# A change to a kernel

A Trainium2 kernel in Tile for eight cores. Each change is traced through the code before it is run; then its result is given, and at the end why.

## The inputs

From the reference program:

~~~python
kernel_name = 'mk_sandwich_d1_jaxref_r4_64e541'
~~~

The reference program's inputs, by name, type and shape, before any split over the cores:

~~~text
L0_attn_x: bfloat16 [2, 2048, 256]
L0_attn_Wq: bfloat16 [256, 256]
L0_attn_Wk: bfloat16 [256, 256]
L0_attn_Wv: bfloat16 [256, 256]
L0_attn_Wo: bfloat16 [256, 256]
L0_attn_q_norm_w: bfloat16 [16]
L0_attn_k_norm_w: bfloat16 [16]
L0_ffn_w1_w: bfloat16 [1024, 256]
L0_ffn_w1_s: bfloat16 [1024]
L0_ffn_w2_w: bfloat16 [1024, 256]
L0_ffn_w2_s: bfloat16 [1024]
L0_ffn_h1_w: bfloat16 [1024, 1024]
L0_ffn_h1_s: bfloat16 [1024]
L0_ffn_h2_w: bfloat16 [1024, 1024]
L0_ffn_h2_s: bfloat16 [1024]
L0_ffn_w3_w: bfloat16 [256, 1024]
L0_ffn_w3_s: bfloat16 [256]
~~~

## The kernel

This version passes the check below.

~~~python
import contextlib
import functools
import numpy as np
import ml_dtypes
import concourse.bass as bass
import concourse.tile as tile
from concourse import mybir
from concourse.libnrt import (
    TRN2_NUM_CORES_PER_NODE,
    PhysicalAddress,
    get_dma_mask_from_physical,
    logical_to_physical_core_id,
)
from concourse.kernels.custom_comms.subchip_allgather import CoreProgram, Write, plan as quad_plan
ACT = mybir.ActivationFunctionType
ALU = mybir.AluOpType
F32 = mybir.dt.float32
BF16 = mybir.dt.bfloat16
T, D, H, HD = 2048, 256, 16, 16
NCH = 4
WCUT = (1536, 1280)
HID = 1024
ALL8 = ("core_a", "core_b", "hbm")
GROUPS = [list(range(8))]
def input_shard_spec():
    return {
        "L0_attn_x": ("core_a", None, None),
        "L0_ffn_w1_w": (ALL8, None),
        "L0_ffn_w1_s": (ALL8,),
        "L0_ffn_w2_w": (ALL8, None),
        "L0_ffn_w2_s": (ALL8,),
        "L0_ffn_h1_w": (ALL8, None),
        "L0_ffn_h1_s": (ALL8,),
        "L0_ffn_h2_w": (ALL8, None),
        "L0_ffn_h2_s": (ALL8,),
        "L0_ffn_w3_w": (None, ALL8),
    }
@functools.cache
def chip_plan():
    node = TRN2_NUM_CORES_PER_NODE
    phys = [logical_to_physical_core_id(lg, 0, trn_type="TRN2") for lg in range(node)]
    progs = {}
    for lg, ps in enumerate(phys):
        first = lg - lg % 8
        masks = [(pd, get_dma_mask_from_physical(ps, pd)) for pd in phys[first : first + 8]]
        taken, writes = 0, {}
        for pd, mask in sorted(masks, key=lambda m: bin(m[1]).count("1")):
            mine = [e for e in range(16) if (mask & ~taken) >> e & 1][:2]
            assert len(mine) == 2
            engines = sum(1 << e for e in mine)
            taken |= engines
            writes[pd] = Write(pd, engines)
        progs[ps] = CoreProgram(ps, lg % 8, tuple(writes[pd] for pd, _ in masks))
    return tuple(progs[ph] for ph in range(node))
def _tables():
    inv = 1.0 / 10000.0 ** (np.arange(0, HD, 2, dtype=np.float32) / HD)
    fr = np.outer(np.arange(T, dtype=np.float32), inv).astype(np.float32)
    c, s = np.cos(fr), np.sin(fr)
    cos = np.concatenate([c, c], 1)
    sin = np.concatenate([-s, s], 1)
    cs = np.stack([cos, sin], 1)
    cs = cs.reshape(4, 4, 4, 32, 2, HD).transpose(2, 1, 3, 0, 4, 5)
    cs = cs.reshape(4, 128, NCH * 2 * HD)
    key = np.arange(128)[None, None, :]
    q = np.arange(32)[None, :, None] + 32 * np.arange(4)[:, None, None]
    m = np.where(key > q, -30000.0, 0.0)
    m = np.tile(m[:, None], (1, 4, 1, 1)).reshape(4, 128, 128)
    ident = np.eye(128)
    rep = np.tile(np.eye(32)[None, :, None, :], (4, 1, 4, 1)).reshape(128, 128)
    per_core = np.concatenate([cs, m], 2)
    rows = np.stack([cos, sin], 1).reshape(16, 128, 2 * HD).transpose(1, 0, 2).reshape(128, 512)
    return (
        per_core.astype(np.float32).astype(ml_dtypes.bfloat16),
        np.concatenate([ident, rep], 1).astype(ml_dtypes.bfloat16),
        rows.astype(np.float32).astype(ml_dtypes.bfloat16),
    )
def kernel(tc, ins, outs):
    nc = tc.nc
    x = ins["L0_attn_x"]
    out = outs[0]
    pc_np, id_np, rt_np = _tables()
    pc_dram = nc.inline_tensor(pc_np, name="per_core_tables")
    id_dram = nc.inline_tensor(id_np, name="ident_tables")
    rt_dram = nc.inline_tensor(rt_np, name="row_tables")
    ET = mybir.EngineType
    I32 = mybir.dt.int32
    pid = nc.sync.partition_id()
    r = nc.sync.snap(pid % 4)
    with tc.sbuf_pool(name="const", bufs=1) as const, tc.sbuf_pool(name="work", bufs=2) as work:
        nc.scalar.preload_act_table_set("natural_log_exp_and_others")
        nw = const.tile([128, 2, HD], BF16, name="nw")
        for n, w in enumerate(("q", "k")):
            nc.gpsimd.dma_start(
                out=nw[:, n, :], in_=ins[f"L0_attn_{w}_norm_w"][:].partition_broadcast(128)
            )
        xt = const.tile([128, NCH, D], BF16, name="xt")
        xv = x[0, :, :].rearrange("(j i r t) d -> r j i t d", j=4, i=4, r=4, t=32)
        tabs = const.tile([128, 128 + 128], BF16, name="tabs")
        idt = const.tile([128, 256], BF16, name="idt")
        nc.scalar.dma_start(out=idt[:], in_=id_dram[:, :])
        wqkv = const.tile([128, 2, 768], BF16, name="wqkv")
        for n, w in enumerate(("Wq", "Wk", "Wv")):
            nc.scalar.dma_start(
                out=wqkv[:, :, n * 256 : (n + 1) * 256],
                in_=ins["L0_attn_" + w][:, :].rearrange("(k p) o -> p k o", p=128),
            )
        for j in range(NCH):
            nc.sync.dma_start(
                out=xt[:, j, :],
                in_=xv[bass.ds(r, 1), j].rearrange("a i t d -> (a i) t d"),
            )
            if j == 0:
                nc.sync.dma_start(
                    out=tabs[:], in_=pc_dram[bass.ds(r, 1), :, :].rearrange("a p f -> (a p) f")
                )
        wo = const.tile([128, 2, 256], BF16, name="wo")
        wn = const.tile([128, 2816], BF16, name="wn")
        sc = const.tile([128, 6], BF16, name="sc")
        nc.sync.dma_start(out=wn[:, 0:256], in_=ins["L0_ffn_w1_w"][:, :])
        nc.sync.dma_start(out=wn[:, 256:512], in_=ins["L0_ffn_w2_w"][:, :])
        nc.sync.dma_start(out=wn[:, 512:1536], in_=ins["L0_ffn_h1_w"][:, :])
        nc.sync.dma_start(out=wn[:, 1536:2560], in_=ins["L0_ffn_h2_w"][:, :])
        nc.sync.dma_start(
            out=wn[:, 2560:2816].rearrange("p (k o) -> p k o", k=2),
            in_=ins["L0_ffn_w3_w"][:, :].rearrange("(k p) o -> p k o", p=128),
        )
        nc.sync.dma_start(out=wo[:], in_=ins["L0_attn_Wo"][:, :].rearrange("(k p) o -> p k o", p=128))
        for n, s in enumerate(("w1", "w2", "h1", "h2")):
            nc.gpsimd.dma_start(out=sc[:, n : n + 1], in_=ins[f"L0_ffn_{s}_s"][:].unsqueeze(1))
        nc.gpsimd.dma_start(out=sc[:, 4:6], in_=ins["L0_ffn_w3_s"][:].rearrange("(k p) -> p k", p=128))
        ident = idt[:, 0:128]
        irep = idt[:, 128:256].rearrange("p (g t) -> p g t", g=4)
        cs = tabs[:, 0:128].rearrange("p (j c d) -> p j c d", j=4, c=2)
        mk = tabs[:, 128:256]
        kr = [const.tile([128, 4, 4, 128], BF16, name=f"kr{j}") for j in range(NCH)]
        kt = [const.tile([128, 4, 4, 4, 32], BF16, name=f"kt{j}") for j in range(NCH)]
        vt = [const.tile([128, 4, H * 17], BF16, name=f"vt{j}") for j in range(NCH)]
        qt = const.tile([128, NCH, 4, 128], BF16, name="qt")
        snd = [const.tile([128, 512 + H * 17], BF16, name=f"snd{j}") for j in range(NCH)]
        qk = [const.tile([128, 2, H, 32], BF16, name=f"qk{j}") for j in range(NCH)]
        rope = const.tile([128, NCH, 2, 2, HD], BF16, name="rope")
        nws = const.tile([128, 2, HD], BF16, name="nws")
        wall = [const.tile([128, 8, n], BF16, name=f"wall{k}") for k, n in enumerate(WCUT)]
        wsnd = [const.tile([128, n], BF16, name=f"wsnd{k}") for k, n in enumerate(WCUT)]
        negm = const.tile([128, NCH, H], BF16, name="negm")
        x1 = const.tile([128, NCH, D], F32, name="x1")
        ao = const.tile([128, NCH, D], BF16, name="ao")
        yo = const.tile([128, NCH, D], BF16, name="yo")
        eps6 = const.tile([128, 1], F32, name="eps6")
        eps5 = const.tile([128, 1], F32, name="eps5")
        nc.vector.memset(eps6[:], 1e-6)
        nc.vector.memset(eps5[:], 1e-5)
        nc.vector.memset(negm[:], 0.0)
        for j in range(NCH):
            nc.vector.memset(kr[j][:], 0.0)
        for j in range(NCH):
            nc.gpsimd.memset(qk[j][:, :, :, 16:32], 0.0)
            nc.gpsimd.memset(qk[j][:, 1, :, 16:17], 1.0)
            nc.gpsimd.memset(snd[j][:, 512:].rearrange("p (h e) -> p h e", e=17)[:, :, 16:17], 1.0)
        flag = const.tile([128, 1], I32, name="flag")
        def norm_weights():
            nw2 = work.tile([128, 2, HD], F32, name="nw2")
            nmx = work.tile([128, 2], F32, name="nmx")
            nc.vector.tensor_mul(nw2[:], nw[:], nw[:])
            nc.vector.tensor_reduce(nmx[:], nw2[:], mybir.AxisListType.X, ALU.max)
            nc.vector.tensor_scalar(flag[:], nmx[:, 0:1], nmx[:, 1:2], 225.0, ALU.mult, ALU.is_gt)
            nc.vector.tensor_copy(nws[:, :, 0:8], nw[:, :, 8:16])
            nc.vector.tensor_copy(nws[:, :, 8:16], nw[:, :, 0:8])
            rope_tables(rope[:], cs, NCH)
        def rope_tables(dst, tab, rows):
            for c, w in enumerate((nw, nws)):
                nc.vector.tensor_mul(
                    dst[:, :, c],
                    tab[:, :, c, :].unsqueeze(2).to_broadcast([128, rows, 2, HD]),
                    w[:].unsqueeze(1).to_broadcast([128, rows, 2, HD]),
                )
        def rstd_of(dst, var, eps, scale=1.0):
            nc.scalar.activation(dst, var, ACT.Ln, bias=eps[:], scale=scale)
            nc.scalar.activation(dst, dst, ACT.Exp, scale=-0.5)
        def rstd_dve(var, n, scale, eps, tag):
            c = 0.703952253
            sv = 1.0 / (0.5 * c**3) ** 2
            v = work.tile([128, n], F32, name=f"v_{tag}")
            y = work.tile([128, n], F32, name=f"y_{tag}")
            a = work.tile([128, n], F32, name=f"a_{tag}")
            nc.vector.tensor_scalar(v[:], var, sv * scale, sv * eps, ALU.mult, ALU.add)
            nc.vector.tensor_scalar(
                y[:].bitcast(I32), v[:].bitcast(I32), -0.5, float(0x5F1FFFF9), ALU.mult, ALU.add
            )
            for k in (2.38924456, 3.0 / c**2):
                if n == 1:
                    nc.vector.scalar_tensor_tensor(a[:], y[:], v[:], y[:], ALU.mult, ALU.mult)
                else:
                    nc.vector.tensor_mul(a[:], y[:], y[:])
                    nc.vector.tensor_mul(a[:], a[:], v[:])
                nc.vector.scalar_tensor_tensor(y[:], a[:], k, y[:], ALU.subtract, ALU.mult)
            return y
        def ln(dst, src, tag, act=False):
            st = work.tile([128, 6], F32, name=f"st_{tag}")
            mv = work.tile([128, 2], F32, name=f"mv_{tag}")
            nc.vector.bn_stats(st[:], src)
            nc.vector.bn_aggr(mv[:], st[:])
            if act:
                y = work.tile([128, 1], F32, name=f"rs_{tag}")
                rstd_of(y[:], mv[:, 1:2], eps5)
            else:
                y = rstd_dve(mv[:, 1:2], 1, 1.0, 1e-5, tag)
            nc.vector.tensor_scalar(dst, src, mv[:, 0:1], y[:], ALU.subtract, ALU.mult)
        def head_rstd(uqk, act):
            u = uqk[:].rearrange("p n h d -> p (n h) d")
            sq = work.tile([128, 2 * H, HD], BF16, name="sq")
            if act:
                nc.scalar.activation(sq[:], u, ACT.Square)
            else:
                nc.vector.tensor_mul(sq[:], u, u)
            ss = work.tile([128, 2 * H], F32, name="ss")
            nc.vector.tensor_reduce(ss[:], sq[:], mybir.AxisListType.X, ALU.add)
            if act:
                rs = work.tile([128, 2 * H], F32, name="rsqk")
                rstd_of(rs[:], ss[:], eps6, scale=1.0 / HD)
            else:
                rs = rstd_dve(ss[:], 2 * H, 1.0 / HD, 1e-6, "qk")
            return rs
        def norm_rope(dst, uqk, rs, rp):
            u = uqk[:].rearrange("p n h d -> p (n h) d")
            un = work.tile([128, 2, H, HD], BF16, name="un")
            nc.vector.tensor_tensor(
                un[:].rearrange("p n h d -> p (n h) d"),
                u,
                rs[:].unsqueeze(2).to_broadcast([128, 2 * H, HD]),
                ALU.mult,
            )
            t1 = work.tile([128, 2, H, HD], BF16, name="t1")
            t2 = work.tile([128, 2, H, HD], BF16, name="t2")
            nc.vector.tensor_mul(t1[:], un[:], rp[:, 0].unsqueeze(2).to_broadcast([128, 2, H, HD]))
            for hf in range(2):
                o = slice(hf * 8, hf * 8 + 8)
                i = slice(8 - hf * 8, 16 - hf * 8)
                nc.vector.tensor_mul(
                    t2[:, :, :, o],
                    un[:, :, :, i],
                    rp[:, 1, :, o].unsqueeze(2).to_broadcast([128, 2, H, 8]),
                )
            nc.vector.tensor_add(dst[:, :, :, 0:16], t1[:], t2[:])
        def heads_transposed(tq, src):
            for g in range(4):
                nc.tensor.transpose(
                    tq[:, g, :], src[:, 4 * g : 4 * g + 4, :].rearrange("p h d -> p (h d)"), ident
                )
        qp = quad_plan(4, 0)
        xp = chip_plan()
        cc_kv, w_inc = {}, {}
        def to_dst(w, ap, sem):
            pa = PhysicalAddress.from_phys(w.dst)
            return bass.Dst(ap, rid=pa.rid, pnc=pa.pnc, write_sem=sem.sem)
        def send_kv(cc, chunks):
            for arm in tc.SwitchCoreId([ET.Pool], n=128):
                me = qp[arm.pa.phys]
                o = me.rank
                for n in chunks:
                    trs = []
                    for w in me.writes:
                        dst = lambda ap: to_dst(w, ap, cc.sems[n])
                        pieces = [
                            (
                                [snd[n][32 * hh : 32 * hh + 17, 0:512]],
                                [dst(kr[n][32 * hh : 32 * hh + 17, o, :, :].rearrange("p g t -> p (g t)"))],
                            )
                            for hh in range(4)
                        ]
                        for i in range(4):
                            pieces.append(
                                ([snd[n][32 * i : 32 * i + 32, 512:]], [dst(vt[n][32 * o : 32 * o + 32, i, :])])
                            )
                        trs.append(bass.RemoteDMATransfer(dma_engine_mask=w.engines, pieces=pieces))
                    cc.remote_dma_fused(trs)
        def send_w(cc, k):
            w_inc[k] = cc.remote_dma_broadcast_einops(
                wall[k][:], wsnd[k][:], remote_sem=cc.sems[NCH + k], repeat="R p f -> S p R f"
            )
        def wait_kv(cc, j):
            cc.wait_inc(cc.sems[j], 16, acquire=[kr[j][:], vt[j][:]])
            for g in range(4):
                nc.vector.tensor_copy(
                    kt[j][:, g].rearrange("p i o t -> p o i t"),
                    kr[j][:, :, g, :].rearrange("p o (i t) -> p o i t", i=4),
                )
        def wait_w(cc, k):
            cc.wait_inc(cc.sems[NCH + k], w_inc[k], acquire=[wall[k][:]])
        every = [const.tile([128, 2, 4, D], BF16, name=f"every{j}") for j in range(NCH)]
        def gather(j):
            with tc.collective(replica_groups=GROUPS, shared_outs=[every[j][:]], sems=1, stream=f"o{j}") as cc:
                for arm in tc.SwitchCoreId([ET.Pool], n=128):
                    me = xp[arm.pa.phys]
                    b, o = me.rank // 4, me.rank % 4
                    trs = []
                    for rank, w in enumerate(me.writes):
                        pa = PhysicalAddress.from_phys(w.dst)
                        dst = lambda ap: bass.Dst(ap, rid=pa.rid, pnc=pa.pnc, write_sem=cc.sems[0].sem)
                        if rank == 0:
                            pieces = [
                                (
                                    [yo[32 * i : 32 * i + 32, j, :]],
                                    [dst(every[j][32 * o : 32 * o + 32, b, i, :])],
                                )
                                for i in range(4)
                            ]
                        else:
                            pieces = [([yo[32 * o : 32 * o + 2, j, 0:16]], [dst(every[j][32 * o : 32 * o + 2, b, 0, 0:16])])]
                        trs.append(bass.RemoteDMATransfer(dma_engine_mask=w.engines, pieces=pieces))
                    cc.remote_dma_fused(trs)
                cc.wait_inc(cc.sems[0], 16, acquire=[every[j][:]])
            for b in range(2):
                (nc.scalar if b and j == 3 else nc.sync).dma_start(
                    out=out[b, :, :].rearrange("(j i p) d -> j p i d", j=4, i=4)[j], in_=every[j][:, b]
                )
        def row_maxima():
            unsafe = nc.values_load(
                flag[0:1, 0:1],
                engines=[ET.SP, ET.PE, ET.Activation, ET.DVE],
                min_val=0,
                max_val=1,
            )
            with (
                tc.sbuf_pool(name="mx", bufs=1) as mp,
                tc.If(unsafe > 0),
            ):
                rt = mp.tile([128, 16, 2, HD], BF16, name="rt")
                rr = mp.tile([128, 16, 2, 2, HD], BF16, name="rr")
                nc.sync.dma_start(out=rt[:].rearrange("p n c d -> p (n c d)"), in_=rt_dram[:, :])
                rope_tables(rr[:], rt[:], 16)
                ka = mp.tile([128, 4, T], BF16, name="ka")
                qa = mp.tile([128, NCH, 4, 128], BF16, name="qa")
                buf = mp.tile([128, 2, H, 32], BF16, name="buf")
                nc.vector.memset(buf[:], 0.0)
                cm = mp.tile([128, 4, 128], F32, name="cm")
                nc.vector.memset(cm[:], 0.0)
                for i in range(4):
                    rows = slice(32 * i, 32 * i + 32)
                    nc.vector.tensor_copy(cm[rows, i, :], mk[rows, :])
                    if i < 3:
                        nc.vector.memset(cm[rows, i + 1 :, :], -30000.0)
                for n in range(16 + NCH):
                    if n < 16:
                        xs = mp.tile([128, D], BF16, name="xs")
                        nc.sync.dma_start(out=xs[:], in_=x[0, 128 * n : 128 * n + 128, :])
                        src, rp = xs[:], rr[:, n]
                    else:
                        src, rp = xt[:, n - 16, :], rope[:, n - 16]
                    xm = mp.tile([128, D], BF16, name="xm")
                    ln(xm[:], src, "x", True)
                    tp = ft([128, 2, 128], BF16)
                    for k in range(2):
                        nc.tensor.transpose(tp[:, k, :], xm[:, k * 128 : (k + 1) * 128], ident)
                    xmt = mp.tile([128, 2, 128], BF16, name="xmt")
                    nc.vector.tensor_copy(xmt[:], tp[:])
                    uqk = ft([128, 2, H, HD], F32)
                    for k in range(2):
                        nc.tensor.matmul(uqk[:], xmt[:, k, :], wqkv[:, k, 0:512], start=k == 0, stop=k == 1)
                    norm_rope(buf, uqk, head_rstd(uqk, True), rp)
                    tq = st([128, 4, 128], BF16)
                    heads_transposed(tq, buf[:, 1 if n < 16 else 0])
                    if n < 16:
                        nc.vector.tensor_copy(ka[:, :, 128 * n : 128 * n + 128], tq[:])
                    else:
                        nc.vector.tensor_copy(qa[:, n - 16], tq[:])
                for j in range(NCH):
                    for h in range(H):
                        g, rows = h // 4, slice(32 * (h % 4), 32 * (h % 4) + 32)
                        mj = mp.tile([128, NCH], F32, name="mj")
                        for kj in range(j + 1):
                            sm = st([128, 512], F32)
                            nc.tensor.matmul(
                                sm[:], qa[rows, j, g, :], ka[rows, g, 512 * kj : 512 * kj + 512], start=True, stop=True
                            )
                            if kj == j:
                                md = mp.tile([128, 512], F32, name="md")
                                nc.vector.tensor_add(md[:], sm[:], cm[:].rearrange("p i t -> p (i t)"))
                            nc.vector.tensor_reduce(
                                mj[:, kj : kj + 1], (md if kj == j else sm)[:], mybir.AxisListType.X, ALU.max
                            )
                        m1 = mp.tile([128, 1], F32, name="m1")
                        nc.vector.tensor_reduce(m1[:], mj[:, 0 : j + 1], mybir.AxisListType.X, ALU.max)
                        nc.vector.tensor_scalar(negm[:, j, h : h + 1], m1[:], -1.0, None, ALU.mult)
        def project_v(j, xnt, pf, copy):
            uv = pf([128, H, HD], F32)
            for k in range(2):
                nc.tensor.matmul(uv[:], xnt[:, k, :], wqkv[:, k, 512:768], start=k == 0, stop=k == 1)
            copy(snd[j][:, 512:].rearrange("p (h e) -> p h e", e=17)[:, :, 0:16], uv[:])
        def project_qk(xnt, pf):
            uqk = pf([128, 2, H, HD], F32)
            for k in range(2):
                nc.tensor.matmul(uqk[:], xnt[:, k, :], wqkv[:, k, 0:512], start=k == 0, stop=k == 1)
            return uqk
        def normed(j, act):
            xn = work.tile([128, D], BF16, name="xn")
            ln(xn[:], xt[:, j, :], "x", act)
            return xn
        def x_transposed(xn, copy):
            tp = ft([128, 2, 128], BF16)
            for k in range(2):
                nc.tensor.transpose(tp[:, k, :], xn[:, k * 128 : (k + 1) * 128], ident)
            xnt = work.tile([128, 2, 128], BF16, name="xnt")
            copy(xnt[:], tp[:])
            return xnt
        def keys(j, pq):
            tk = pq([128, 4, 128], BF16)
            heads_transposed(tk, qk[j][:, 1])
            nc.vector.tensor_copy(snd[j][:, 0:512], tk[:].rearrange("p g t -> p (g t)"))
        def qkv(j):
            xn = normed(j, False)
            yield "lag", 3.0
            xnt = x_transposed(xn, nc.vector.tensor_copy)
            yield "pe", 0.2, 0.9
            yield "lag", 0.9
            project_v(j, xnt, ft, nc.vector.tensor_copy)
            yield "pe", 0.3, 0.9
            up = project_qk(xnt, ft)
            uqk = const.tile([128, 2, H, HD], F32, name="uqk")
            nc.vector.tensor_copy(uqk[:], up[:])
            norm_rope(qk[j], uqk, head_rstd(uqk, False), rope[:, j])
            yield "pe", 0.6, 1.2
            yield "lag", 6.0
            keys(j, ft)
            yield "pe", 0.3, 0.9
        def queries(j, pq):
            nc.vector.tensor_copy(qk[j][:, 0, :, 16], negm[:, j, :])
            tq = pq([128, 4, 128], BF16)
            heads_transposed(tq, qk[j][:, 0])
            nc.vector.tensor_copy(qt[:, j], tq[:])
        with (
            tc.psum_pool(name="ps_s", bufs=3) as pss,
            tc.psum_pool(name="ps_o", bufs=1) as pso,
            tc.psum_pool(name="ps_f", bufs=1) as psf,
            contextlib.ExitStack() as stack,
        ):
            ft = lambda shape, dt: psf.tile(shape, dt, name="f")
            ot = lambda shape, dt: pso.tile(shape, dt, name="o_ps")
            st = lambda shape, dt: pss.tile(shape, dt, name="s_ps")
            inbound = contextlib.ExitStack()
            cc_done = inbound.close
            cc_kv[0] = inbound.enter_context(
                tc.collective(
                    replica_groups=GROUPS,
                    shared_outs=[a[:] for a in kr + vt + wall],
                    sems=NCH + len(WCUT),
                    stream="in",
                )
            )
            cc = cc_kv[0]
            with tc.manual_schedule(engines={ET.Pool, ET.DVE, ET.Activation}):
                for n, (a, b) in enumerate(
                    ((0, 256), (256, 512), (512, 1536), (1536, 2560), (2560, 2688), (2688, 2816))
                ):
                    nc.gpsimd.tensor_scalar(
                        wn[:, a:b], wn[:, a:b], sc[:, n : n + 1], 0.5 if n == 1 else 1.0, ALU.mult, ALU.mult
                    )
                for j in range(NCH):
                    nc.gpsimd.memset(every[j][:], 0.0)
                def prepare(k):
                    lo = sum(WCUT[:k])
                    for b in range(0, WCUT[k] // 128, 8):
                        m = min(8, WCUT[k] // 128 - b)
                        tw = st([128, m, 128], BF16)
                        for q in range(m):
                            c = lo + 128 * (b + q)
                            nc.tensor.transpose(tw[:, q, :], wn[:, c : c + 128], ident)
                        nc.scalar.copy(
                            wsnd[k][:, 128 * b : 128 * (b + m)], tw[:].rearrange("p a b -> p (a b)")
                        )
                copy = nc.scalar.copy
                xn0 = normed(0, True)
                norm_weights()
                xnt0 = x_transposed(xn0, copy)
                xn1 = normed(1, True)
                u0 = project_qk(xnt0, st)
                rs0 = head_rstd(u0, True)
                xnt1 = x_transposed(xn1, copy)
                project_v(0, xnt0, ot, copy)
                norm_rope(qk[0], u0, rs0, rope[:, 0])
                u1 = project_qk(xnt1, st)
                rs1 = head_rstd(u1, True)
                keys(0, st)
                prepare(0)
                project_v(1, xnt1, ot, copy)
                norm_rope(qk[1], u1, rs1, rope[:, 1])
                keys(1, st)
                prepare(1)
                send_kv(cc, (0, 1))
                for k in range(2):
                    send_w(cc, k)
            row_maxima()
            fp = stack.enter_context(tc.sbuf_pool(name="ffn", bufs=2))
            gp = stack.enter_context(tc.sbuf_pool(name="glu", bufs=1))
            ptp = stack.enter_context(tc.sbuf_pool(name="pt", bufs=3))
            order = tc.manual_schedule(engines={ET.PE, ET.Activation, ET.Pool})
            order.__enter__()
            wait_kv(cc, 0)
            queries(0, st)
            wait_kv(cc, 1)
            queries(1, st)
            wait_w(cc, 0)
            def late_chunk(j):
                yield from qkv(j)
                send_kv(cc, (j,))
                queries(j, ft)
                yield "pe", 0.3, 0.9
                yield "lag", 7.5
                if j == 2:
                    wait_w(cc, 1)
                wait_kv(cc, j)
                if j == 3:
                    cc_done()
            acts, bank = {}, [ft]
            def scores(j, kb, pt):
                kj, ki = kb // 4, kb % 4
                lo = 32 * ki if kj == j else 0
                nq = 128 - lo
                sp = [pss.tile([128, 2, 512], F32, name="s_ps") for _ in range(2)]
                for g in range(4):
                    for hh in range(4):
                        rows = slice(32 * hh, 32 * hh + 32)
                        nc.tensor.matmul(
                            sp[hh // 2][:, hh % 2, g * nq : (g + 1) * nq],
                            kt[kj][rows, g, ki, :, :].rearrange("p o t -> p (o t)"),
                            qt[rows, j, g, lo:128],
                            start=g == 0,
                            stop=kj != j and g == 3,
                        )
                if kj == j:
                    for hh in range(4):
                        rows = slice(32 * hh, 32 * hh + 32)
                        nc.tensor.matmul(
                            sp[hh // 2][:, hh % 2, 0 : 4 * nq].rearrange("p (g q) -> p g q", g=4)[:, :, 0:32],
                            mk[rows, :],
                            irep[rows],
                            start=False,
                            stop=True,
                        )
                for u in range(2):
                    nc.scalar.activation(
                        pt[:, 2 * u : 2 * u + 2, :, lo:128],
                        sp[u][:, :, 0 : 4 * nq].rearrange("p b (g q) -> p b g q", g=4),
                        ACT.Exp,
                        scale=0.25,
                    )
            def values(j, kb, pt, o_ps):
                kj, ki = kb // 4, kb % 4
                last = kb == 4 * j + 3
                for hh in range(4):
                    for g in range(4):
                        h = 4 * g + hh
                        nc.tensor.matmul(
                            o_ps[:, h, :],
                            pt[:, hh, g, :],
                            vt[kj][:, ki, h * 17 : h * 17 + 17],
                            start=kb == 0 and h == 0,
                            stop=last and h == 15,
                        )
                if last:
                    rl = work.tile([128, H], F32, name="rl")
                    nc.vector.reciprocal(rl[:], o_ps[:, :, 16])
                    nc.vector.tensor_tensor(
                        ao[:, j, :].rearrange("p (h d) -> p h d", d=HD),
                        o_ps[:, :, 0:16],
                        rl[:].unsqueeze(2).to_broadcast([128, H, HD]),
                        ALU.mult,
                    )
            def transposed(src, name):
                tp = ft([128, 2, 128], BF16)
                for k in range(2):
                    nc.tensor.transpose(tp[:, k, :], src[:, k * 128 : (k + 1) * 128], ident)
                dst = work.tile([128, 2, 128], BF16, name=name)
                nc.vector.tensor_copy(dst[:], tp[:])
                return dst
            def project(j):
                yield "lag", 1.3
                aot = transposed(ao[:, j, :], "aot")
                yield "pe", 0.2, 0.9
                yield "lag", 0.9
                wo_ps = ft([128, D], F32)
                for k in range(2):
                    nc.tensor.matmul(wo_ps[:], aot[:, k, :], wo[:, k, :], start=k == 0, stop=k == 1)
                ws = work.tile([128, D], F32, name="ws")
                nc.vector.tensor_copy(ws[:], wo_ps[:])
                yl = work.tile([128, D], F32, name="yl")
                ln(yl[:], ws[:], "wo")
                nc.vector.tensor_add(x1[:, j, :], yl[:], xt[:, j, :])
                xn = work.tile([128, D], BF16, name="xn2")
                ln(xn[:], x1[:, j, :], "x1")
                yield "pe", 0.3, 0.9
                yield "lag", 6.5
                acts["x", j] = transposed(xn[:], "xnt2")
                yield "pe", 0.2, 0.9
                yield "lag", 0.9
            def glu(j):
                xnt = acts["x", j]
                a1 = fp.tile([128, 8, 128], BF16, name="a1")
                for hf in range(2):
                    for n in range(2):
                        p = bank[0]([128, 4, 128], F32)
                        for o in range(4):
                            for k in range(2):
                                nc.tensor.matmul(
                                    p[:, o, :],
                                    wall[0][:, 4 * hf + o, n * 256 + k * 128 : n * 256 + k * 128 + 128],
                                    xnt[:, k, :],
                                    start=k == 0,
                                    stop=k == 1,
                                )
                        if n == 0:
                            h1 = gp.tile([128, 4, 128], F32, name="h1")
                            nc.vector.tensor_copy(h1[:], p[:])
                            th = gp.tile([128, 4, 128], F32, name="th")
                            nc.scalar.activation(th[:], h1[:], ACT.Tanh, scale=0.5)
                            sl = gp.tile([128, 4, 128], F32, name="sl")
                            nc.vector.scalar_tensor_tensor(sl[:], th[:], 1.0, h1[:], ALU.add, ALU.mult)
                            yield "pe", 0.53, 1.2
                            yield "lag", 2.0
                        else:
                            nc.vector.tensor_mul(a1[:, 4 * hf : 4 * hf + 4, :], sl[:], p[:])
                            yield "pe", 0.53, 1.4
                yield "lag", 1.4
                acts["a1", j] = a1
            def hidden(j, layer):
                src = acts[f"a{layer + 1}", j]
                if j < 3:
                    pre = fp.tile([128, 8, 128], F32, name="pre")
                else:
                    dst = fp.tile([128, 8, 128], BF16, name=f"a{layer + 2}")
                for hf in range(2):
                    p = bank[0]([128, 4, 128], F32)
                    for o in range(4):
                        for k in range(8):
                            base = 128 * k + 512 * (1 - layer)
                            nc.tensor.matmul(
                                p[:, o, :],
                                wall[layer][:, 4 * hf + o, base : base + 128],
                                src[:, k, :],
                                start=k == 0,
                                stop=k == 7,
                            )
                        if o < 3:
                            yield "hold", 0.53, 0
                    if j < 3:
                        nc.vector.tensor_copy(pre[:, 4 * hf : 4 * hf + 4, :], p[:])
                    else:
                        nc.scalar.activation(dst[:, 4 * hf : 4 * hf + 4, :], p[:], ACT.Gelu)
                    yield "pe", 0.53, 1.2
                if j < 3:
                    acts["pre", j] = pre
                    yield "lag", 1.2
                    yield "gelu", layer
                else:
                    acts[f"a{layer + 2}", j] = dst
                    yield "lag", 0.8
            def gelu(j, layer):
                dst = fp.tile([128, 8, 128], BF16, name=f"a{layer + 2}")
                nc.scalar.activation(dst[:], acts["pre", j][:], ACT.Gelu)
                acts[f"a{layer + 2}", j] = dst
            def down(j):
                a3 = acts["a3", j]
                f_ps = ft([128, D], F32)
                for k in range(8):
                    nc.tensor.matmul(f_ps[:], a3[:, k, :], wall[1][:, k, 1024:1280], start=k == 0, stop=k == 7)
                fs = work.tile([128, D], F32, name="ws")
                nc.vector.tensor_copy(fs[:], f_ps[:])
                yl = work.tile([128, D], F32, name="yl")
                ln(yl[:], fs[:], "f")
                nc.vector.tensor_add(yo[:, j, :], yl[:], x1[:, j, :])
                yield "pe", 1.1, 0.9
                gather(j)
            def row_chunk(j):
                yield from project(j)
                yield from glu(j)
                yield from hidden(j, 0)
                yield from hidden(j, 1)
                yield from down(j)
            class Filler:
                def __init__(self):
                    self.t = 0.0
                    self.tasks = []
                    self.held = None
                    self.behind = 2.0
                    self.room = 0.0
                    self.single, self.free = True, 0.0
                def add(self, j):
                    self.tasks.append([j, row_chunk(j), self.t, None, 0.0])
                def step(self):
                    if self.held is None and self.t < self.free:
                        return None
                    for task in [self.held] if self.held else list(self.tasks):
                        while task[3] is None and task[2] <= self.t:
                            what, *arg = next(task[1], ("end",))
                            if what == "end":
                                self.tasks.remove(task)
                                break
                            if what == "lag":
                                task[2] = max(task[2], task[4] + arg[0])
                            elif what == "gelu":
                                task[3] = arg[0]
                            else:
                                self.held = task if what == "hold" else None
                                task[4] = self.t + arg[0]
                                if self.single:
                                    self.free = task[4] + arg[1]
                                return arg[0]
                    return None
                def fill(self, span, own):
                    start = self.t
                    self.room = min(self.room, 0.6) + span - own
                    while self.room > 0.25:
                        cost = self.step()
                        if cost is None:
                            break
                        self.room -= cost
                        self.t += cost
                    self.t = max(self.t + own, start + span)
                def require(self, key):
                    for task in list(self.tasks):
                        if task[0] == key:
                            for _ in task[1]:
                                pass
                            self.tasks.remove(task)
                def window(self):
                    did = [t for t in self.tasks if t[3] is not None]
                    for n, t in enumerate(did):
                        gelu(t[0], t[3])
                        t[2], t[3] = self.t + self.behind + 2.0 + n, None
                def finish(self):
                    while self.tasks:
                        cost = self.step()
                        if cost is not None:
                            self.t += cost
                        elif any(t[3] is not None for t in self.tasks):
                            self.window()
                        elif self.tasks:
                            self.t = min(t[2] for t in self.tasks)
            blocks = [(j, kb) for j in range(NCH) for kb in range(4 * (j + 1))]
            windows = {(2, 3), (3, 0), (3, 10)}
            fill = Filler()
            for j in (2, 3):
                fill.tasks.append([("send", j), late_chunk(j), 9.0 * (j - 2), None, 9.0 * (j - 2)])
            pts, o_tiles = {}, {}
            for n in range(len(blocks) + 1):
                span = 0.4
                if n < len(blocks):
                    j, kb = blocks[n]
                    if kb == 0 and j > 1:
                        fill.require(("send", j))
                    pt = pts[n] = ptp.tile([128, 4, 4, 128], BF16, name="pt")
                    lo = 32 * (kb % 4) if kb // 4 == j else 0
                    if lo:
                        nc.vector.memset(pt[:, :, :, 0:lo], 0.0)
                    scores(j, kb, pt)
                    span = 0.1 + 1.71 * (128 - lo) / 128
                    if (j, kb) in windows:
                        fill.window()
                        span += 3.5
                    fill.fill(span, 1.15)
                if n > 0:
                    pj, pkb = blocks[n - 1]
                    if pkb == 0:
                        o_tiles[pj] = pso.tile([128, H, 17], F32, name="o_ps")
                    values(pj, pkb, pts.pop(n - 1), o_tiles[pj])
                    if pkb == 4 * pj + 3:
                        fill.add(pj)
            fill.behind, fill.single, fill.free = 0.5, False, 0.0
            bank[0] = st
            fill.finish()
            order.__exit__(None, None, None)
~~~

## The check

Each version is built for the chip and then run in the instruction-level simulator with its race detector on. The run must end, and the outputs must be finite and agree with the reference within bounds. A version can fail by a data race, a semaphore race, a deadlock, NaN or inf, wrong values, a read of memory that it has not written, or a refusal by the build. The simulator fills memory that was never written with NaN and refuses most reads of bytes that still belong to an earlier tile. Tile gives a tile its slot at its first write; tiles of one tag take their slots in the order in which the code first writes them, while other ready work may be reordered; a deadlock over slots is found when the kernel is built.

## Change 1, to the kernel above

~~~diff
--- before.py
+++ after.py
@@ -493,7 +493,7 @@
             fp = stack.enter_context(tc.sbuf_pool(name="ffn", bufs=2))
             gp = stack.enter_context(tc.sbuf_pool(name="glu", bufs=1))
             ptp = stack.enter_context(tc.sbuf_pool(name="pt", bufs=3))
-            order = tc.manual_schedule(engines={ET.PE, ET.Activation, ET.Pool})
+            order = tc.manual_schedule(engines={ET.PE, ET.Activation, ET.Pool, ET.DVE})
             order.__enter__()
             wait_kv(cc, 0)
             queries(0, st)
@@ -614,10 +614,10 @@
                             th = gp.tile([128, 4, 128], F32, name="th")
                             nc.scalar.activation(th[:], h1[:], ACT.Tanh, scale=0.5)
                             sl = gp.tile([128, 4, 128], F32, name="sl")
+                            yield "pe", 0.53, 1.2
+                            yield "lag", 2.2
+                        else:
                             nc.vector.scalar_tensor_tensor(sl[:], th[:], 1.0, h1[:], ALU.add, ALU.mult)
-                            yield "pe", 0.53, 1.2
-                            yield "lag", 2.0
-                        else:
                             nc.vector.tensor_mul(a1[:, 4 * hf : 4 * hf + 4, :], sl[:], p[:])
                             yield "pe", 0.53, 1.4
                 yield "lag", 1.4
~~~

### Trace

1. Hunk by hunk.
 - Hunk 1: `manual_schedule(engines={ET.PE, ET.Activation, ET.Pool, ET.DVE})` now covers the vector engine from `wait_kv(cc, 0)` to `order.__exit__`. It touches every vector instruction there, and so every slot that a vector read frees.
 - Hunk 2: in `glu`, the `sl` instruction leaves the `n == 0` branch for the head of the `n == 1` branch, and the lag goes from 2.0 to 2.2. It touches `gp` tags `h1`, `th`, `sl` (pool "glu", `bufs=1`) and the later `p`.

2. Operands of the moved line: `sl`, `th` and `h1` are SBUF fp32 [128, 4, 128], as before. The Python names still hold in the next trip, because the generator is one frame and `n == 0` always precedes `n == 1`. No new memory or dtype appears, so legality and an unwritten read are closed by `nc.vector.tensor_copy(h1[:], p[:])` and the Tanh line.

3. Lifetimes. Formerly `h1` and `th` were both written and last read before the yield. Now they stay live across `yield "pe", 0.53, 1.2`, until that task's next step. Question: can another `row_chunk` run its own `n == 0` step within that gap? Each tag has one slot. A second `h1` copy must wait until the first `h1` is released, which needs the first task's `sl` instruction. With DVE in the manual order, an earlier-written copy cannot be overtaken by a later-written `sl`. The Filler has to be run by hand.

4. Main loop, first trips, `own` 1.15. At n=0, `t` goes 0 to 1.81 and late chunk 2 is lagging at 3.0. At n=2 it takes its 0.2 step at 3.19. Row 0 is added at n=4 (`t` 7.50), row 1 at n=12 (20.60).

5. Middle trips. Row 0 reaches `glu` half 0, n=0 at block 19 (`t` 34.96). Block 20 gives the step to row 1, whose step there is the `wo` projection, with no `gp` tile. Row 0 takes n=1 at block 21, half 1 at blocks 24 and 25. Row 1 stays behind at its `xnt2` step until block 33 (63.55), and enters `glu` at block 34 (65.36), after row 0 has left it. Row 0's steps at blocks 35 and 36 are `hidden(0, 1)`, which uses `fp`, not `gp`. So no collision over `h1` shows in the main loop.

6. `finish`, with `single` False and `bank[0] = st`. `t` begins at 78.78 with rows 0 to 3 present. Row 0 spends four steps to 80.90. Row 1 does n=1 of half 0 (81.43), then n=0 of half 1 (81.96), and lags to 84.16. Rows 2 and 3 do `aot` (82.16, 82.36) and `wo` (83.36, 83.66), so their 6.5 lags end at 89.86 and 90.16. Row 1 completes half 1 at 84.69, row 0 finishes `down` at 85.96, and row 1 runs `hidden(1, 0)` from 86.09 to 90.33.

7. Then row 2 writes `xnt2` (to 90.53) and row 3 writes its own (to 90.73). The 0.9 lags end at 91.43 and 91.63. At 91.43 row 2 issues `glu` half 0, n=0: `h1`, `th`, yield, and `t` becomes 91.96. Its lag of 2.2 now holds it until 94.16. Row 1 parks on "gelu". `step` goes on to row 3, ready since 91.63, and row 3 issues its own n=0: matmuls, then `tensor_copy(h1[:], p[:])`. The margins are wide: row 3 is ready 0.2 after row 2 begins, while row 2 is away 2.2.

8. Emitted DVE order is therefore: row 2 `h1` copy; row 3 `h1` copy; later row 2 `sl`. Row 3's copy needs the only `h1` slot. That slot belongs to row 2's tile until row 2's `sl` has read it. Row 2's `sl` stands behind row 3's copy on a queue whose order is fixed. Neither can go first. The Trainium skill's PSUM page states that the VectorE queue is strict FIFO, so the engine cannot overtake either.

9. Could the old placement have hidden this? There `h1` was freed within the step, while row 3's `sl` wrote its slot before row 2's `a1` product read it; a scheduler free to reorder DVE could put the product first. Hunk 1 removes that freedom, so it closes a cycle on `sl` as well, had hunk 2 been absent.

10. Remaining places, briefly. In each step `ft` tiles are read out before another task runs, and `hold` keeps `hidden` whole, so ordered DVE is consistent there. `uqk` is read before its yield. `send_kv` precedes its `wait_kv` in the text on every core.

11. Weighing. The cycle over the `h1` slot depends only on build-time emission, so it is met on every schedule, and a slot deadlock is found at build. No race, NaN or value fault comes before it. The forecast is a deadlock between row 3's `h1` copy and row 2's `sl`.

Verdict before the run: it deadlocks (chance of passing: 4 in 100).

### Result

The version deadlocked.

~~~text
concourse.bass_interp.DeadlockException: Deadlock detected!
Tile h1_4980 (needed by I-4981, InstTensorCopy from kernel.py::613) is waiting for a slot of tag 'h1' (without tag= or offset=, a tile's tag is its name) of pool 'glu' (bufs=1); all of that tag's slots are held by h1_4965.
If the tiles on a line above must be live at the same time, raise bufs= for their tag or give some of them another tag.
Core 0, ins I-4983, InstActivation from kernel.py::615 deadlocked waiting for instruction I-4981, InstTensorCopy from kernel.py::613 to complete in instruction I-4983
Core 0, ins I-4986, InstActivation from kernel.py::659 deadlocked waiting for instruction I-4983, InstActivation from kernel.py::615 to start in instruction I-4986
Core 0, ins I-4996, InstTensorScalarPtr from kernel.py::620 deadlocked waiting for instruction I-4981, InstTensorCopy from kernel.py::613 to start in instruction I-4996
Core 0, ins I-4997, InstTensorTensor from kernel.py::621 deadlocked waiting for instruction I-4996, InstTensorScalarPtr from kernel.py::620 to complete in instruction I-4997
Core 0, ins I-5008, InstTensorCopy from kernel.py::613 deadlocked waiting for instruction I-4981, InstTensorCopy from kernel.py::613 to start in instruction I-5008
Core 0, ins I-5008, InstTensorCopy from kernel.py::613 deadlocked waiting for instruction I-4997, InstTensorTensor from kernel.py::621 to start in instruction I-5008
Core 0, ins I-5010, InstActivation from kernel.py::615 deadlocked waiting for instruction I-5008, InstTensorCopy from kernel.py::613 to complete in instruction I-5010
Core 0, ins I-5010, InstActivation from kernel.py::615 deadlocked waiting for instruction I-4983, InstActivation from kernel.py::615 to start in instruction I-5010
Core 0, ins I-5010, InstActivation from kernel.py::615 deadlocked waiting for instruction I-4986, InstActivation from kernel.py::659 to start in instruction I-5010
Core 0, ins I-5014, InstMatmult from kernel.py::636
~~~

## Trying a fix

Step 8 found it: the copy at line 613, I-4981, needs h1_4980 while h1_4965 holds pool 'glu' tag 'h1' (bufs=1), and the releasing `sl` instruction stands later on DVE. Both rows need `h1` and `th` across the yield, so each needs two slots within the same SBUF total.

~~~diff
--- before.py
+++ after.py
@@ -417,5 +417,5 @@
             yield "pe", 0.3, 0.9
             up = project_qk(xnt, ft)
-            uqk = const.tile([128, 2, H, HD], F32, name="uqk")
+            uqk = gp.tile([128, 2, H, HD], F32, name="h1")
             nc.vector.tensor_copy(uqk[:], up[:])
             norm_rope(qk[j], uqk, head_rstd(uqk, False), rope[:, j])
@@ -492,5 +492,5 @@
             row_maxima()
             fp = stack.enter_context(tc.sbuf_pool(name="ffn", bufs=2))
-            gp = stack.enter_context(tc.sbuf_pool(name="glu", bufs=1))
+            gp = stack.enter_context(tc.sbuf_pool(name="glu", bufs=2))
             ptp = stack.enter_context(tc.sbuf_pool(name="pt", bufs=3))
             order = tc.manual_schedule(engines={ET.PE, ET.Activation, ET.Pool, ET.DVE})
@@ -614,10 +614,9 @@
                             th = gp.tile([128, 4, 128], F32, name="th")
                             nc.scalar.activation(th[:], h1[:], ACT.Tanh, scale=0.5)
-                            sl = gp.tile([128, 4, 128], F32, name="sl")
                             yield "pe", 0.53, 1.2
                             yield "lag", 2.2
                         else:
-                            nc.vector.scalar_tensor_tensor(sl[:], th[:], 1.0, h1[:], ALU.add, ALU.mult)
-                            nc.vector.tensor_mul(a1[:, 4 * hf : 4 * hf + 4, :], sl[:], p[:])
+                            nc.vector.scalar_tensor_tensor(th[:], th[:], 1.0, h1[:], ALU.add, ALU.mult)
+                            nc.vector.tensor_mul(a1[:, 4 * hf : 4 * hf + 4, :], th[:], p[:])
                             yield "pe", 0.53, 1.4
                 yield "lag", 1.4
~~~

Rows 2 and 3 are the only pair between their `n == 0` and `n == 1` steps, so two slots let both copies pass before either release. Four 2048-byte slots replace the three of `glu` plus the const `uqk`, so the space total stays the same. `uqk` lives within one step beside at most one row's `h1`. The Filler's times do not move. The remaining risk is a later slot cycle under ordered DVE that this stop hid; the recount through `finish` shows none. Chance of passing: 85 in 100.

The patched version passed the check.

The run confirms that no slot cycle remains with vector order and the late `sl` arithmetic kept; the patched version was not run on a chip. The patch cures the fault for the check. It gives up the separate `sl` tile, so `th` stays live until the `a1` product. Keeping row 3 out of `glu` until row 2's products are written would be another place to mend. Whether `bufs=2` alone would have passed, without the space savings, is untested.

## Why change 1 failed

Rule, from the code and the message: with one slot for a tag, a tile's last reader must not stand behind the tag's next first write, whether in one engine's fixed order or through other waits; otherwise the tag needs a slot for every tile live at once. Before the change, `sl` was written before the yield, so `h1` had its last reader in the same step, and DVE was not in the manual order that covers `glu`.

On a chip. The build stops while the instructions are being ordered, so no program exists and nothing reaches a chip.

The trace in hindsight. Step 8 decided it, with the times of step 7; the message repeats its two waits. That the tiles belong to rows 2 and 3 is likely, since the message names no rows. Step 10 is loose in one clause: `hold` keeps each half of `hidden` whole, not both, since the "pe" yield between the halves clears `self.held`; each half's `p` is read before that yield, so nothing turns on it. The result supports the inference in step 8 that DVE, once listed, keeps written order. Step 9's second cycle, over `sl` with hunk 1 alone, was not run, though the code supports it. The patched version avoids it too: each row's result goes into its own `th`, which has two slots, and the product follows in the same step.

To carry over. When an engine joins a fixed order, or a read moves across a yield, run the interleaving by hand. For each tag, count the tiles whose last read stands behind another task's first write in that order. Together with the new tile they must not exceed the tag's slots.
